# A change to a kernel

A Trainium2 kernel in raw Bass. Each change is traced through the code before it is run; then its result is given, and at the end why.

## The inputs

The reference program's inputs, by name, type and shape:

~~~text
L0_attn_x: float32 [4, 2048, 256]
L0_attn_w_q: float32 [256, 256]
L0_attn_w_k: float32 [256, 256]
L0_attn_w_v: float32 [256, 256]
L0_attn_w_o: float32 [256, 256]
L0_attn_b_o: float32 [256]
L0_ffn_gate_w: float32 [8, 256]
L0_ffn_gate_b: float32 [8]
L0_ffn_w1: float32 [8, 512, 256]
L0_ffn_b1: float32 [8, 512]
L0_ffn_w3: float32 [8, 512, 256]
L0_ffn_b3: float32 [8, 512]
L0_ffn_w2: float32 [8, 256, 256]
L0_ffn_b2: float32 [8, 256]
L0_ffn_sw1: float32 [512, 256]
L0_ffn_sb1: float32 [512]
L0_ffn_sw3: float32 [512, 256]
L0_ffn_sb3: float32 [512]
L0_ffn_sw2: float32 [256, 256]
L0_ffn_sb2: float32 [256]
~~~

## The kernel

This version passes the check below. Parts that the changes do not touch are left out, as marked.

~~~python
from contextlib import ExitStack
import numpy as np
import concourse.bass as bass
from concourse import mybir
P = 128
B, SEQ, D = 4, 2048, 256
T = B * SEQ
H, HD = 16, 16
PREFIX = (224 // 16) ** 2
E, F = 8, 256
KT = D // P
CH = 512
TPC = CH // P
NCH = T // CH
BCH = SEQ // CH
NT = T // P
TEAM = 4
TEAMS = H // TEAM
EPS = 1e-5
ALPHA, LIMIT = 1.702, 7.0
Q_SLOTS = (0, 0, 1)
K_SLOTS = (0, 1, 0)
SROWS = len(Q_SLOTS) * HD
GUARD = 2
KROWS = SROWS + GUARD
STRIP = 64
MASKED = -1.0e38
VA_W = 32
STRIP_W = 32
GREATEST = 3.0e38
ROUTED = 2 * T // CH + E - 1
# ... lines 32 to 34 left out
RW = D + LINE
# ... lines 36 to 52 left out
class Phase:
    def __init__(self, nc, ctx, name):
        self.nc, self.ctx, self.name = nc, ctx, name
        self.sems = []
        ctx.callback(self.end)
    def end(self):
        if self.sems:
            self.nc.clear_and_free_semaphores(self.sems)
            self.nc.all_engine_barrier()
    def sb(self, name, shape, dt=F32):
        return self.ctx.enter_context(self.nc.sbuf_tensor(f"{self.name}_{name}", shape, dt))
    def sb2(self, name, shape, dt=F32):
        return [self.sb(f"{name}{s}", shape, dt) for s in range(2)]
    def ps(self, name, shape):
        return self.ctx.enter_context(self.nc.psum_tensor(f"{self.name}_{name}", shape, F32))
    def sem(self, name):
        self.sems.append(self.nc.alloc_semaphore(f"{self.name}_{name}"))
        return self.sems[-1]
    def sem2(self, name):
        return [self.sem(f"{name}{s}") for s in range(2)]
# ... lines 73 to 99 left out
def bcast(ap, at, shape):
    return ap.unsqueeze(at).broadcast_to(shape)
def chunks_in(ap, count):
    return ap[:, 0:count * TPC * D].rearrange("p (c j d) -> p c j d", c=count, j=TPC)
def build(nc, x, w_attn, w_gate, b_o, gate_b, w_experts, out):
    def dram(name, shape, dt=F32):
        return nc.dram_tensor(name, shape, dt, kind="Internal").ap()
    qk_parts = dram("qk_parts", (NCH, 2, 2, D, CH))
    v_scr = dram("v_scr", (NCH, TEAMS, P, TPC * TEAM * HD))
    guard = dram("guard", (B, TEAMS, TEAM, GUARD, SEQ))
# ... lines 110 to 112 left out
    sums = dram("sums", (T + CH, D))
    rows_in = dram("rows_in", (ROUTED * CH, RW))
    x_ch = x.rearrange("b (c j p) d -> (b c) p j d", j=TPC, p=P)
    out_ch = out.rearrange("b (c p j) d -> (b c) p j d", j=TPC, p=P)
    ctx_ch = ctx_scr.rearrange("(c j p) d -> c p j d", j=TPC, p=P)
# ... lines 118 to 122 left out
    with ExitStack() as whole:
        keep = Phase(nc, whole, "keep")
        ident = keep.sb("ident", [P, P])
        power = keep.sb("power", [P, TPC])
        minus_one = keep.sb("minus_one", [P, TPC])
        heads_of = keep.sb("heads_of", [P, STRIP_W], BF16)
        norms = keep.sb("norms", [P, NCH])
        gw = keep.sb("gw", [P, KT, E])
        tails = keep.sb("tails", [P, NT, TAIL])
        own = keep.sb("own", [P, ROUTED, E])
# ... lines 133 to 136 left out
        x_loaded = [keep.sem(f"rows{b}_loaded") for b in range(RING)]
        w_loaded = keep.sem2("weights_loaded")
        with ExitStack() as first_half:
# ... lines 140 to 147 stand in the diff
                out_bias = out_first.sb("bias", [P, D])
                out_loaded = out_first.sem("loaded")
# ... lines 150 to 156 stand in the diff
                    def load_first(sp):
                        sp.dma_start(first_rows[:, :, 0:D], tok_ch[0]).then_inc(x_loaded[0], 16)
                        sp.dma_start(first_weights[:], w_experts[E]).then_inc(w_loaded[0], 16)
# ... lines 160 to 219 stand in the diff
    dve.wait_ge(stats_done[s], (n + 1) * TPC)
    dve.sem_inc(stats_seen, 1)
    for j in range(TPC):
        nc.vector.bn_aggr(mv[:, j], stats[:, j]).then_inc(mv_done[s], 1)
def inverse_roots(nc, pool, power, s, mv, std, rstd, mv_done, mv_seen, std_done, rstd_done, k):
# ... lines 225 to 228 left out
    nc.gpsimd.tensor_tensor(rstd[s][:], std[s][:], power[:], ALU.pow).then_inc(rstd_done[s], 1)
def offsets(nc, pool, minus_one, s, mv, negated, rstd, shift, negated_done, rstd_done, shift_done, k):
    nc.gpsimd.tensor_tensor(negated[s][:], mv[s][:, :, 0], minus_one[:], ALU.mult).then_inc(negated_done[s], 1)
# ... lines 232 to 234 left out
def transposes(nc, psum, src, ident):
    for k in range(KT):
        for j in range(TPC):
            last = nc.tensor.transpose(psum[:, k, j * P:(j + 1) * P], src[:, j, k * P:(k + 1) * P], ident[:])
    return last
PARTS3 = ((0, 0), (0, 1), (1, 0))
def product(nc, psum, left, right, lsl, rsl):
    steps = [(k, a, b) for k in range(KT) for a, b in PARTS3]
    for i, (k, a, b) in enumerate(steps):
# ... lines 244 to 252 stand in the diff
        mv = ph.sb2("mv", [P, TPC, 2])
        std = ph.sb2("std", [P, TPC])
        rstd = ph.sb2("rstd", [P, TPC])
        negated = ph.sb2("negated", [P, TPC])
        shift = ph.sb2("shift", [P, TPC])
        xt = [[ph.sb(f"xt{s}_{h}", [P, KT, CH], F32R) for h in ("hi", "lo")] for s in range(2)]
        qk = ph.sb2("qk", [P, 2, 4, CH], F32R)
        square = ph.sb("square", [P, 4, CH], BF16)
        va = ph.sb2("va", [P, TEAMS, TPC, TEAM * HD])
        psT = ph.ps("psT", [P, KT, CH])
        psP = [ph.ps(f"psP{i}", [P, 2 * CH]) for i in range(3)]
        x_loaded, x_normed = ph.sem2("x_loaded"), ph.sem2("x_normed")
        stats_done, mv_done = ph.sem2("stats_done"), ph.sem2("mv_done")
        stats_seen, mv_seen = ph.sem("stats_seen"), ph.sem("mv_seen")
        std_done, rstd_done = ph.sem2("std_done"), ph.sem2("rstd_done")
        negated_done, shift_done = ph.sem2("negated_done"), ph.sem2("shift_done")
        turned, xt_done, lo_done = ph.sem2("x_turned"), ph.sem2("xt_hi_done"), ph.sem2("xt_lo_done")
        q_done, v_done = ph.sem2("qk_product_done"), ph.sem2("v_product_done")
# ... lines 271 to 277 stand in the diff
            @block.sync
            def _(sp):
                def load(n, s):
# ... lines 281 to 292 stand in the diff
                        sp.wait_ge(q_lo[s], n * 2 + side + 1)
                        for part in range(2):
                            sp.dma_start(
                                qk_parts[chunk_of(n, s), side, part].rearrange("a (h r) t -> r (a h) t", r=P),
                                qk[s][:, part, 2 * side:2 * side + 2, :].bitcast(F32)).then_inc(qk_stored[s], 16)
                    sp.wait_ge(v_copied[s], n + 1)
                    sp.dma_start(v_scr[chunk_of(n, s)].rearrange("a q p w -> p (a q) w"),
# ... lines 300 to 314 stand in the diff
                    pe.wait_ge(x_normed[s], n * TPC + TPC)
                    if s == 1:
                        pe.wait_ge(lo_done[0], n + 1)
                        pe.wait_ge(bounded[1], n)
                    else:
                        pe.wait_ge(lo_done[1], n)
                        pe.wait_ge(bounded[0], n)
                    transposes(nc, psT, xn[s], ident).then_inc(turned[s], 1)
                def norm_sums(n, s):
                    pe.wait_ge(squared[s], n * 2 + 2)
                    for m in range(4):
                        strip = slice(m * STRIP_W, (m + 1) * STRIP_W)
                        last = nc.tensor.matmul(psT[strip, 0, :], heads_of[:], square[:, m], start=True, stop=True,
                                                skip_group_check=True)
# ... lines 329 to 335 stand in the diff
                            norm_sums(*prv)
                        if s == 1:
                            pe.wait_ge(squared[0], n * 2 + side + 1)
                        else:
                            pe.wait_ge(squared[1], n * 2)
                        for m in range(2):
                            at = (2 * side + m) * P
                            last = product(nc, psP[side][:, m * CH:(m + 1) * CH], wqkv, xt[s],
                                           slice(at, at + P), slice(0, CH))
                        last.then_inc(q_done[s], 1)
                    if nxt is not None:
                        turn(*nxt)
# ... lines 348 to 355 left out
                    if nxt is None:
                        norm_sums(n, s)
                in_pairs(pe, NCH, step)
            @block.scalar
            def _(act):
                def hi(n, s):
                    act.wait_ge(turned[s], n + 1)
                    nc.scalar.activation(xt[s][0][:], psT[:], ACT.Copy).then_inc(xt_done[s], 1)
                def normalize(n, s):
                    act.wait_ge(shift_done[s], n + 1)
                    act.wait_ge(turned[s], n)
# ... lines 367 to 376 stand in the diff
                    prod = [psP[side][:].rearrange("p (m t) -> p m t", m=2) for side in range(2)]
                    for side in range(2):
                        act.wait_ge(q_done[s], n * 2 + side + 1)
                        nc.scalar.activation(qk[s][:, 0, 2 * side:2 * side + 2], prod[side], ACT.Copy)\
                            .then_inc(q_hi[s], 1)
                    if nxt is not None:
                        hi(*nxt)
                    if prv is not None:
                        act.wait_ge(summed[prv[1]], prv[0] + 1)
                    for side in range(2):
                        act.wait_ge(q_lo[s], n * 2 + side + 1)
                        nc.scalar.activation(square[:, 2 * side:2 * side + 2], prod[side], ACT.Square)\
                            .then_inc(squared[s], 1)
                in_pairs(act, NCH, step)
            @block.vector
            def _(dve):
                V = nc.vector
                def measure(n, s):
                    dve.wait_ge(x_loaded[s], n * 16 + 16)
                    dve.wait_ge(shift_done[s], n)
                    stats_of(nc, dve, xin[s], stats[s], mv[s], n, s, stats_done, stats_seen, mv_done)
                def lo(n, s):
                    dve.wait_ge(xt_done[s], n + 1)
                    V.tensor_tensor(xt[s][1][:], psT[:], xt[s][0][:].bitcast(F32), ALU.subtract)\
                        .then_inc(lo_done[s], 1)
                def bound(n, s):
# ... lines 403 to 413 stand in the diff
                        dve.wait_ge(q_hi[s], n * 2 + side + 1)
                        V.tensor_tensor(qk[s][:, 1, 2 * side:2 * side + 2],
                                        psP[side][:].rearrange("p (m t) -> p m t", m=2),
                                        qk[s][:, 0, 2 * side:2 * side + 2].bitcast(F32), ALU.subtract)\
                            .then_inc(q_lo[s], 1)
                    if nxt is not None:
                        lo(*nxt)
                    if after(n):
                        measure(n + 1, s)
                    dve.wait_ge(v_stored[s], n * 16)
                    dve.wait_ge(v_done[s], n + 1)
                    V.tensor_copy(va[s][:], psP[2][:].rearrange("p (j q w) -> p q j w", j=TPC, q=TEAMS)).then_inc(v_copied[s], 1)
                    if nxt is None:
# ... lines 427 to 433 stand in the diff
        row = ph.sb("row", [1, P])
        bounds = ph.sb("bounds", [1, P // 2])
        bound = ph.sb("bound", [1, 1])
        flagf = ph.sb("flagf", [1, 1])
        flag = ph.sb("flag", [1, 1], I32)
        qs = ph.sb("qs", [SROWS, SEQ], F32R)
        ks = ph.sb("ks", [SROWS, SEQ], F32R)
# ... lines 441 to 443 left out
        top = ph.sb("top", [P, SEQ // P])
        minus = ph.sb("minus", [P, SEQ // P])
# ... lines 446 to 448 left out
        zeroed, made = ph.sem("masks_zeroed"), ph.sem("masks_made")
        step, row_turned = ph.sem("bound_steps"), ph.sem("row_turned")
        loaded, scored, tops, negated = (ph.sem(n) for n in ("head_loaded", "scores_ready", "maxima", "negated"))
        minus_turned, cut, stored = (ph.sem(n) for n in ("maxima_turned", "parts_cut", "parts_stored"))
        HEADS = B * H
        QT = SEQ // P
        LOADS = 2 * len(Q_SLOTS)
        def all_heads(eng, head):
            needed = eng.value_load(flag[0:1, 0:1], min_val=0, max_val=1)
            with eng.If(needed > 0):
                with eng.Fori(0, B) as b:
                    with eng.Fori(0, TEAMS) as team:
                        for h in range(TEAM):
# ... lines 462 to 467 stand in the diff
                V = nc.vector
                V.tensor_reduce(greatest[:], norms[:], AX_X, ALU.max).then_inc(step, 1)
                dve.wait_ge(row_turned, 1)
                V.tensor_copy(row[:], pst[0:1, :]).then_inc(step, 1)
                dve.wait_ge(step, 2)
                V.tensor_tensor(bounds[:], row[:, 0:P // 2], row[:, P // 2:], ALU.mult).then_inc(step, 1)
                dve.wait_ge(step, 3)
                V.tensor_reduce(bound[:], bounds[:], AX_X, ALU.max).then_inc(step, 1)
                dve.wait_ge(step, 4)
                V.tensor_scalar(flagf[:], bound[:], SAFE * SAFE * HD, None, ALU.is_gt).then_inc(step, 1)
                dve.wait_ge(step, 5)
                V.tensor_copy(flag[:], flagf[:]).then_inc(step, 1)
            @block.tensor
            def _(pe):
                pe.wait_ge(step, 1)
# ... lines 483 to 495 stand in the diff
                pool.wait_ge(zeroed, 3)
                nc.gpsimd.affine_select(out=identb[:], in_=identb[:], compare_op=ALU.not_equal, fill=1.0,
                                        base=0, pattern=[[-1, P]], channel_multiplier=1).then_inc(made, 1)
                left = PREFIX - P
                nc.gpsimd.affine_select(out=tri[:], in_=tri[:], compare_op=ALU.is_ge, fill=MASKED,
                                        base=0, pattern=[[-1, P]], channel_multiplier=1).then_inc(made, 1)
                nc.gpsimd.affine_select(out=pre[:, left:], in_=pre[:, left:], compare_op=ALU.is_ge, fill=MASKED,
                                        base=-left, pattern=[[-1, P - left]], channel_multiplier=1)\
                    .then_inc(made, 1)
        with nc.Block() as block:
            @block.sync
            def _(sp):
                sp.sem_inc(stored, 1)
                def head(b, team, h, n):
                    sp.wait_ge(scored, n * QT + 1)
                    for side, buf, slots in ((0, qs, Q_SLOTS), (1, ks, K_SLOTS)):
                        for i, p in enumerate(slots):
                            sp.dma_start(
                                buf[i * HD:(i + 1) * HD].bitcast(F32).rearrange("r (c t) -> r c t", c=BCH),
                                qk_parts[bass.ds(b * BCH, BCH), side, p, bass.ds(team * TEAM * HD + h * HD, HD), :]
                                .rearrange("c r t -> r c t")).then_inc(loaded, 16)
                all_heads(sp, head)
            @block.tensor
            def _(pe):
                pe.sem_inc(scored, 1)
                def head(b, team, h, n):
                    pe.wait_ge(loaded, (n + 1) * 16 * LOADS)
                    for t in range(QT):
                        keys = max((t + 1) * P, PREFIX)
                        masked = (t + 1) * P > PREFIX
                        pe.wait_ge(tops, n * QT + t + 1)
                        for c in range(0, keys, CH):
                            end = min(c + CH, keys)
                            diagonal = masked and end == keys
                            last = nc.tensor.matmul(pss[:, c:end], qs[:, t * P:(t + 1) * P], ks[:, c:end],
                                                    start=True, stop=not diagonal)
                            if diagonal:
                                mask = pre if t * P < PREFIX else tri
                                last = nc.tensor.matmul(pss[:, keys - P:keys], identb[:], mask[:],
                                                        start=False, stop=True)
                        last.then_inc(scored, 1)
                    pe.wait_ge(negated, n + 1)
                    nc.tensor.transpose(pst[0:QT, :], minus[:], ident[:]).then_inc(minus_turned, 1)
                all_heads(pe, head)
            @block.vector
            def _(dve):
                V = nc.vector
                dve.sem_inc(tops, 1)
                def head(b, team, h, n):
                    for t in range(QT):
                        keys = max((t + 1) * P, PREFIX)
                        dve.wait_ge(scored, n * QT + t + 2)
                        V.tensor_reduce(top[:, t:t + 1], pss[:, 0:keys], AX_X, ALU.max).then_inc(tops, 1)
                    dve.wait_ge(tops, n * QT + QT + 1)
                    V.tensor_scalar(minus[:], top[:], -1.0, None, ALU.mult).then_inc(negated, 1)
                    dve.wait_ge(minus_turned, n + 1)
                    dve.wait_ge(stored, n * 16 * GUARD + 1)
                    V.tensor_copy(part[:, 0], pst[0:QT, :]).then_inc(cut, 1)
                    dve.wait_ge(cut, n * GUARD + 1)
                    V.tensor_tensor(part[:, 1], pst[0:QT, :], part[:, 0].bitcast(F32), ALU.subtract).then_inc(cut, 1)
                all_heads(dve, head)
            @block.scalar
            def _(act):
                def head(b, team, h, n):
                    act.wait_ge(cut, n * GUARD + GUARD)
                    for g in range(GUARD):
                        act.dma_start(guard[bass.ds(b, 1), bass.ds(team, 1), h, g].rearrange(
                            "a q (t p) -> t (a q p)", p=P), part[:, g].bitcast(F32)).then_inc(stored, 16)
                all_heads(act, head)
# ... lines 565 to 579 left out
HALVES = TEAM // 2
PLACE = 24
SBUFS = 3
PBUFS = 4
# ... lines 584 to 600 left out
for u in RING_UNITS:
    HALF_ORDER += [(u, half) for half in range(HALVES)]
# ... lines 603 to 607 left out
USED_AT = {u: at + 1 for at, u in enumerate(VALUE_ORDER)}
HALF_AT = {uh: e for e, uh in enumerate(HALF_ORDER)}
EXPED_AT = {uh: at + 1 for at, uh in enumerate(uh for uh in HALF_ORDER if not late(uh[0]))}
VECTOR_AT = {uh: at for at, uh in enumerate(uh for uh in HALF_ORDER if late(uh[0]))}
LOG2E = 1.4426950408889634
LOWEST = -126.0
# ... lines 614 to 620 stand in the diff
        ks = ph.sb2("ks", [P, HALVES, SEQ], F32R)
        vin = ph.sb2("vin", [P, SEQ // P, TEAM * HD])
        ones = ph.sb("ones", [GUARD, CH])
        ones_made, ones_set = ph.sem("ones_made"), ph.sem("ones_set")
        first = [ph.sem(f"first_team_loaded{c}") for c in range(BCH)]
        loaded = ph.sem2("heads_loaded")
        FIRST_LOADS = 2 * 2 * len(Q_SLOTS) + 1
        LOADS = 2 * TEAM * len(Q_SLOTS) + 1 + 2
        def load_parts(eng, team, cols, done, side):
            s, b, at = team % 2, team // TEAMS, team % TEAMS * TEAM * HD
            chunks = slice(b * BCH + cols.start, b * BCH + cols.stop)
            width = slice(cols.start * CH, cols.stop * CH)
            for i, part in enumerate((Q_SLOTS, K_SLOTS)[side]):
                rows = qk_parts[chunks, side, part, at:at + TEAM * HD, :].rearrange(
                    "c (g h r) t -> h r g c t", g=HALVES, h=2)
                for h in range(2):
                    to = (qs, ks)[side][s][h * STRIP + i * HD:h * STRIP + (i + 1) * HD, :, width].bitcast(F32)
                    if cols.stop - cols.start == 1:
                        eng.dma_start(to, rows[h, :, :, 0]).then_inc(done, 16)
                    else:
                        for g in range(HALVES):
                            eng.dma_start(to[:, g].rearrange("r (c t) -> r c t", t=CH), rows[h, :, g])\
                                .then_inc(done, 16)
        def load_values(eng, team, cols, done):
            chunks = slice(team // TEAMS * BCH + cols.start, team // TEAMS * BCH + cols.stop)
            eng.dma_start(vin[team % 2][:, cols.start * TPC:cols.stop * TPC].rearrange("p (c j) w -> p c (j w)", j=TPC),
                          v_scr[chunks, team % TEAMS].rearrange("c p w -> p c w")).then_inc(done, 16)
        def load_heads(eng, team, cols, done):
# ... lines 649 to 670 stand in the diff
        frac = ph.sb2("frac", [P, 2, CH])
        poly = ph.sb2("poly", [P, 2, CH])
        osb = ph.sb2("osb", [P, CH])
        rden = ph.sb2("rden", [P, TPC * TEAM])
        cout = ph.sb2("cout", [P, TPC, TEAM * HD])
        tri = ph.sb("tri", [P, P])
        pre = ph.sb("pre", [P, 2 * P])
        ZR = 12
# ... lines 679 to 682 left out
        zeros = ph.sb("zeros", [P, ZR, RW])
# ... lines 684 to 687 left out
        made, filled = ph.sem("masks_made"), ph.sem("masks_filled")
        cleared, placed = ph.sem("values_cleared"), ph.sem("values_placed")
        scored, exped, masked, used = (ph.sem(n) for n in ("scores_ready", "probs_ready", "probs_masked", "probs_used"))
        late_read, late_step, late_done = ph.sem("late_scores_read"), ph.sem2("late_steps"), ph.sem("late_probs_ready")
        o_copied, o_turned = ph.sem("out_copied"), ph.sem("out_turned")
        inverted, c_done = ph.sem("denominators_inverted"), ph.sem("context_done")
        stored = ph.sem2("context_stored")
# ... lines 695 to 712 left out
        def wait_probs_free(eng, u):
            if u in RING_OF:
                if RING_OF[u] >= PBUFS:
                    eng.wait_ge(used, USED_AT[RING_UNITS[RING_OF[u] - PBUFS]])
            elif late(u - NU):
                eng.wait_ge(used, USED_AT[u - NU])
        def wait_probs_ready(eng, u):
            for half in range(HALVES):
                if (u, half) in EXPED_AT:
                    eng.wait_ge(exped, EXPED_AT[u, half])
                else:
                    eng.wait_ge(late_done, VECTOR_AT[u, half] + 1)
        def wait_scores_read(eng, e):
            if e >= 0:
                if HALF_ORDER[e] in EXPED_AT:
# ... lines 728 to 739 stand in the diff
        with nc.Block() as block:
            @block.gpsimd
            def _(pool):
# ... lines 743 to 746 left out
                nc.gpsimd.affine_select(out=pre[:, 0:P + left], in_=pre[:, 0:P + left], compare_op=ALU.is_gt, fill=0.0,
                                        base=left, pattern=[[0, P + left]], channel_multiplier=-1).then_inc(made, 1)
                nc.gpsimd.affine_select(out=pre[:, P + left:], in_=pre[:, P + left:], compare_op=ALU.is_ge,
                                        fill=0.0, base=left, pattern=[[1, P - left]],
                                        channel_multiplier=-1).then_inc(made, 1)
                nc.gpsimd.affine_select(out=tri[:], in_=tri[:], compare_op=ALU.is_ge, fill=0.0,
                                        base=0, pattern=[[1, P]], channel_multiplier=-1).then_inc(made, 1)
                nc.gpsimd.memset(zeros[:], 0.0).then_inc(z_made, 1)
                nc.gpsimd.iota(spare[:], pattern=[[1, ZR]], base=0, channel_multiplier=ZR).then_inc(z_made, 1)
# ... lines 756 to 761 left out
                for s in range(2):
                    pool.wait_ge(stored[s], ALL_TEAMS * BCH // 2 * 16)
            @block.sync
            def _(sp):
# ... lines 766 to 783 left out
                sp.wait_ge(stored[0], ((TEAMS - 1) * BCH // 2 + 1) * 16)
# ... lines 785 to 788 left out
            def _(pe):
                pe.wait_ge(ones_set, 4 * 16)
                def scores(u, halves):
# ... lines 792 to 794 left out
                    if i == 0:
                        pe.wait_ge(loaded[s], loads_by(team) * 16)
                    if team == 0 and blocks[0][0] == 0:
                        pe.wait_ge(first[c], FIRST_LOADS * 16)
                    for half in halves:
                        e = HALF_AT[u, half]
                        wait_scores_read(pe, e - SBUFS)
                        for kt, q0, at in blocks:
                            for h in range(2):
                                rows = slice(h * STRIP, h * STRIP + KROWS)
# ... lines 805 to 809 left out
                def values(u):
# ... lines 811 to 816 left out
                    if blocks[0][0] == 0:
                        pe.wait_ge(placed, c + 1 if team == 0 else BCH + team)
# ... lines 819 to 832 left out
                for r in range(len(RING_UNITS) + TURN):
                    if r < len(RING_UNITS):
                        u = RING_UNITS[r]
                        scores(u, range(HALVES))
# ... lines 837 to 840 left out
                    if 0 <= r - VALUES < len(RING_UNITS):
                        u = RING_UNITS[r - VALUES]
                        values(u)
                        if late_of(u) and u % NU == LATE_USED:
# ... lines 845 to 851 stand in the diff
                    for half in range(HALVES):
                        e = HALF_AT[u, half]
                        act.wait_ge(scored, e + 1)
                        nc.scalar.activation(probs_of(u)[:, half * 2:half * 2 + 2, start:],
                                             pss[e % SBUFS][:, :, start:], ACT.Exp, scale=HD ** -0.5)\
                            .then_inc(exped, 1)
            @block.vector
            def _(dve):
                V = nc.vector
                def place(team, cols):
# ... lines 862 to 864 left out
                    else:
                        dve.wait_ge(loaded[s], loads_by(team) * 16)
                        wait_from_one(dve, used, (team - 1) * NU)
                    tiles = slice(cols.start * TPC, cols.stop * TPC)
                    V.tensor_copy(va[s][:, tiles].rearrange("p t (h w) -> p (t h) w", w=VA_W)[:, :, 1:1 + HD],
                                  vin[s][:, tiles].rearrange("p t (h d) -> p (t h) d", d=HD)).then_inc(placed, 1)
                def clear(s):
                    V.memset(va[s][:], 0.0).then_inc(cleared, 1)
# ... lines 873 to 888 left out
                def power_of(u, half, side, stage):
                    f, p, to = frac[side], poly[side], probs_of(u)[:, half * 2:half * 2 + 2]
# ... lines 891 to 913 left out
                    else:
                        V.scalar_tensor_tensor(to, p[:], 1.0, to, ALU.add, ALU.mult).then_inc(late_done, 1)
# ... lines 916 to 929 left out
                dve.wait_ge(made, 3)
# ... lines 931 to 957 left out
def attention_out(nc, ident, power, minus_one, wo, gw, x_ch, ctx_ch, x1_scr, tok_ch, logits,
                  first_cin, bias, first_loaded):
    with ExitStack() as ctx:
        ph = Phase(nc, ctx, "out")
        cin = [first_cin, ph.sb("cin", [P, TPC, D])]
        xin = ph.sb2("xin", [P, TPC, D])
# ... lines 964 to 1022 left out
            def _(pool):
                def roots(i, c):
                    n, s = divmod(c, 2)
                    inverse_roots(nc, pool, power, s, mv[i], std[i], rstd[i], mv_done[i], mv_seen, std_done[i],
                                  rstd_done[i], n)
                    offsets(nc, pool, minus_one, s, mv[i], negated[i], rstd[i], shift[i], negated_done[i],
                            rstd_done[i], shift_done[i], n)
                for k in range(STEPS):
                    if chunk(k - ADD):
                        roots(1, k - ADD)
                    if chunk(k - PROJECT):
                        roots(0, k - PROJECT)
# ... lines 1035 to 1149 left out
def route(nc, ident, gate_b, logits, tails, own, slot, expert_of, load_first):
    with ExitStack() as ctx:
        ph = Phase(nc, ctx, "route")
# ... lines 1153 to 1166 left out
        before = ph.sb("before", [P, P])
        ones = ph.sb("ones", [P, NT])
# ... lines 1169 to 1177 left out
        base = ph.sb("base", [P, E])
# ... lines 1179 to 1184 left out
        made, zeroed, loaded = ph.sem("made"), ph.sem("zeroed"), ph.sem("loaded")
        step, exped, counted = ph.sem("vector_steps"), ph.sem("exp_done"), ph.sem("counted")
        shift = CH.bit_length() - 1
        with nc.Block() as block:
            @block.sync
            def _(sp):
                sp.dma_start(gb[:], bcast(gate_b, 0, [P, E])).then_inc(loaded, 16)
                load_first(sp)
            @block.gpsimd
            def _(pool):
                nc.gpsimd.memset(ones[:], 1.0).then_inc(made, 1)
                nc.gpsimd.memset(onesq[:], 1.0).then_inc(zeroed, 1)
                nc.gpsimd.iota(lane[:], pattern=[[1, E]], base=0, channel_multiplier=0,
                               allow_small_or_imprecise_dtypes=True).then_inc(made, 1)
                nc.gpsimd.iota(chunk0[:], pattern=[[CH, ROUTED]], base=0, channel_multiplier=0,
                               allow_small_or_imprecise_dtypes=True).then_inc(made, 1)
                nc.gpsimd.memset(past[:, :, 0:1], 1.0).then_inc(made, 1)
                nc.gpsimd.iota(tails[:, :, 0].rearrange("p (c j) -> p c j", j=TPC),
                               pattern=[[CH, NCH], [1, TPC]], base=0, channel_multiplier=TPC,
                               allow_small_or_imprecise_dtypes=True).then_inc(made, 1)
                pool.wait_ge(zeroed, 1)
                nc.gpsimd.affine_select(out=before[:], in_=onesq[:], compare_op=ALU.is_gt, fill=0.0,
                                        base=0, pattern=[[1, P]], channel_multiplier=-1).then_inc(made, 1)
            @block.scalar
            def _(act):
                act.wait_ge(step, 2)
                nc.scalar.activation(ex[:], ex[:], ACT.Exp).then_inc(exped, 1)
            @block.tensor
            def _(pe):
                pe.wait_ge(made, 6)
                pe.wait_ge(step, BOTH_STEP)
                nc.tensor.matmul(psp[:].rearrange("p t e -> p (t e)"), before[:],
                                 both[:].rearrange("p t e -> p (t e)"), start=True, stop=True).then_inc(counted, 1)
                nc.tensor.matmul(pst[:].rearrange("p t e -> p (t e)"), onesq[:],
                                 both[:].rearrange("p t e -> p (t e)"), start=True, stop=True).then_inc(counted, 1)
# ... lines 1220 to 1278 left out
        ph = Phase(nc, ctx, "moe")
        wraw = [first_raw, ph.sb("wraw", [P, WROW])]
        w = [[ph.sb(f"w{s}_{h}", [P, WM], F32R) for h in ("hi", "lo")] for s in range(2)]
        ring = [first_rows] + [ph.sb(f"rows{b}", [P, TPC, RW]) for b in range(1, RING)]
# ... lines 1283 to 1298 left out
        whole = {p: ph.sb(f"acc{p}", [P, 2, TPC, D])[:] for p in range(3)}
        whole.update({4 + i: chunks_in(wraw[i][:], 2) for i in range(2)})
        whole[6] = chunks_in(u[:].rearrange("p f t -> p (f t)"), 2)
# ... lines 1302 to 1319 left out
        w_hi, w_lo, w_bias = (ph.sem2(n) for n in ("weights_hi", "weights_lo", "biases_copied"))
# ... lines 1321 to 1783 left out
~~~

## The check

Each version is built for the chip and then run in the instruction-level simulator with its race detector on. The run must end, and the outputs must be finite and agree with the reference within bounds. A version can fail by a data race, a semaphore race, a deadlock, NaN or inf, wrong values, a read of memory that it has not written, or a refusal by the build. The simulator fills memory that was never written with NaN and refuses most reads of bytes that still belong to an earlier tile. The race detector takes semaphore waits and drains, with what follows from them, as order. Queue order serves between TensorE's matmuls and transposes, except in the row-tile case below; on another engine it does not order a compute instruction's write after an earlier compute instruction's read, whatever the distance. It also counts as data races, when nothing orders them, two engines on one PSUM bank and 32-partition quadrant, reads included; two matmuls from different row tiles of one tiling mode into one bank and quadrant; and two Pool instructions in which different Q7 cores both read or both write the same 16 partitions, the cores being counted from each operand's start partition. A wait on an engine's compute instruction covers its earlier compute instructions. Most reads of SBUF or PSUM bytes last written under another tensor's name are refused, padding included.

## Change 1, to the kernel above

~~~diff
--- before.py
+++ after.py
@@ -140,8 +140,9 @@
             weights = Phase(nc, first_half, "weights")
             wo = [weights.sb(f"wo_{h}", [P, KT, D], F32R) for h in ("hi", "lo")]
             wqkv = [weights.sb(f"wqkv_{h}", [P, KT, 3 * D], F32R) for h in ("hi", "lo")]
-            prepare(nc, ident, power, minus_one, heads_of, wqkv, wo, gw, w_attn, w_gate, guard)
-            project(nc, ident, power, minus_one, heads_of, norms, wqkv, x_ch, qk_parts, v_scr)
+            qk_stored, v_stored = weights.sem2("qk_stored"), weights.sem2("v_stored")
+            project(nc, ident, power, minus_one, heads_of, norms, wqkv, wo, gw, w_attn, w_gate, guard, x_ch,
+                    qk_parts, v_scr, qk_stored, v_stored)
             with ExitStack() as between:
                 out_first = Phase(nc, between, "out_first")
                 out_cin = out_first.sb("cin", [P, TPC, D])
@@ -150,7 +151,7 @@
                 def load_out_first(sp):
                     sp.dma_start(out_bias[:], bcast(b_o, 0, [P, D])).then_inc(out_loaded, 16)
                     sp.dma_start(out_cin[:], ctx_run[0]).then_inc(out_loaded, 16)
-                attend(nc, ident, norms, qk_parts, v_scr, guard, ctx_ch, rows_in, sums, load_out_first)
+                attend(nc, ident, norms, qk_parts, v_scr, guard, qk_stored, v_stored, ctx_ch, rows_in, sums, load_out_first)
                 with nc.psum_tensor("logits", [P, NT, E], F32) as logits:
                     attention_out(nc, ident, power, minus_one, wo, gw, x_run, ctx_run, x1_scr, tok_ch, logits,
                                   out_cin, out_bias, out_loaded)
@@ -160,60 +161,6 @@
                     route(nc, ident, gate_b, logits, tails, own, slot, expert_of, load_first)
         experts(nc, ident, tok_ch, rows_in, rin_ch, sum_ch, sums, w_experts, tails, own, slot, expert_of, x1_scr, out_ch,
                 first_rows, first_weights, x_loaded, w_loaded)
-def prepare(nc, ident, power, minus_one, heads_of, wqkv, wo, gw, w_attn, w_gate, guard):
-    with ExitStack() as ctx:
-        ph = Phase(nc, ctx, "prep")
-        raw = ph.sb("raw", [P, 4, KT, D])
-        zeros = ph.sb("zeros", [P, SEQ // 2])
-        made = ph.sem("constants_made")
-        iz = ph.sem("identity_zeroed")
-        loaded = [ph.sem(f"weight{m}_loaded") for m in range(5)]
-        hi_done = ph.sem("hi_done")
-        lo_done = ph.sem("lo_done")
-        zeroed = ph.sem("scratch_zeroed")
-        parts = [(raw[:, m], [wqkv[h][:, :, m * D:(m + 1) * D] for h in range(2)]) for m in range(3)]
-        parts += [(raw[:, 3], [wo[h][:] for h in range(2)])]
-        with nc.Block() as block:
-            @block.gpsimd
-            def _(pool):
-                nc.gpsimd.memset(ident[:], 0.0).then_inc(iz, 1)
-                nc.gpsimd.memset(power[:], -0.5).then_inc(made, 1)
-                nc.gpsimd.memset(minus_one[:], -1.0).then_inc(made, 1)
-                nc.gpsimd.memset(zeros[:], 0.0).then_inc(made, 1)
-                nc.gpsimd.memset(heads_of[:], 0.0).then_inc(iz, 1)
-                pool.wait_ge(iz, 2)
-                nc.gpsimd.affine_select(out=ident[:], in_=ident[:], compare_op=ALU.not_equal, fill=1.0,
-                                        base=0, pattern=[[-1, P]], channel_multiplier=1).then_inc(made, 1)
-                own = heads_of[:, 0:P // HD]
-                nc.gpsimd.memset(own, 1.0).then_inc(iz, 1)
-                pool.wait_ge(iz, 3)
-                nc.gpsimd.affine_select(out=own, in_=own, compare_op=ALU.is_ge, fill=0.0, base=0,
-                                        pattern=[[-HD, P // HD]], channel_multiplier=1).then_inc(iz, 1)
-                pool.wait_ge(iz, 4)
-                nc.gpsimd.affine_select(out=own, in_=own, compare_op=ALU.is_ge, fill=0.0, base=HD - 1,
-                                        pattern=[[HD, P // HD]], channel_multiplier=-1).then_inc(iz, 1)
-                pool.wait_ge(iz, 5)
-                pool.wait_ge(made, 4)
-                rows = B * H
-                pool.dma_start(guard.rearrange("b q h g (i t) -> (b q h) (g i) t", i=2),
-                               bcast(zeros[0:rows, :], 1, [rows, 2 * GUARD, SEQ // 2])).then_inc(zeroed, 16)
-                pool.wait_ge(zeroed, 16)
-            @block.sync
-            def _(sp):
-                for m in range(4):
-                    sp.dma_start(raw[:, m], w_attn[m]).then_inc(loaded[m], 16)
-                sp.dma_start(gw[:], w_gate).then_inc(loaded[4], 16)
-                sp.wait_ge(loaded[4], 16)
-            @block.scalar
-            def _(act):
-                for m, (whole, cut) in enumerate(parts):
-                    act.wait_ge(loaded[m], 16)
-                    nc.scalar.activation(cut[0], whole, ACT.Copy).then_inc(hi_done, 1)
-            @block.vector
-            def _(dve):
-                for m, (whole, cut) in enumerate(parts):
-                    dve.wait_ge(hi_done, m + 1)
-                    nc.vector.tensor_tensor(cut[1], whole, cut[0].bitcast(F32), ALU.subtract).then_inc(lo_done, 1)
 def stats_of(nc, dve, src, stats, mv, n, s, stats_done, stats_seen, mv_done):
     for j in range(TPC):
         nc.vector.bn_stats(stats[:, j], src[:, j]).then_inc(stats_done[s], 1)
@@ -244,9 +191,19 @@
         last = nc.tensor.matmul(psum, left[a][:, k, lsl], right[b][:, k, rsl],
                                 start=(i == 0), stop=(i == len(steps) - 1))
     return last
-def project(nc, ident, power, minus_one, heads_of, norms, wqkv, x_ch, qk_parts, v_scr):
+def project(nc, ident, power, minus_one, heads_of, norms, wqkv, wo, gw, w_attn, w_gate, guard, x_ch, qk_parts, v_scr,
+            qk_stored, v_stored):
     with ExitStack() as ctx:
         ph = Phase(nc, ctx, "proj")
+        raw = ph.sb("raw", [P, 4, KT, D])
+        zeros = ph.sb("zeros", [P, SEQ // 2])
+        made = ph.sem("constants_made")
+        iz = ph.sem("identity_zeroed")
+        loaded = [ph.sem(f"weight{m}_loaded") for m in range(5)]
+        cut_hi, cut_lo = ph.sem("weights_hi"), ph.sem("weights_lo")
+        zeroed = ph.sem("scratch_zeroed")
+        parts = [(raw[:, m], [wqkv[h][:, :, m * D:(m + 1) * D] for h in range(2)]) for m in range(3)]
+        parts += [(raw[:, 3], [wo[h][:] for h in range(2)])]
         xin = ph.sb2("xin", [P, TPC, D])
         xn = ph.sb2("xn", [P, TPC, D])
         stats = ph.sb2("stats", [P, TPC, 6])
@@ -271,7 +228,6 @@
         q_hi, q_lo = ph.sem2("qk_hi"), ph.sem2("qk_lo")
         v_copied = ph.sem2("v_copied")
         squared, summed, bounded = ph.sem2("squared"), ph.sem2("norms_summed"), ph.sem2("norms_bounded")
-        qk_stored, v_stored = ph.sem2("qk_stored"), ph.sem2("v_stored")
         def after(n):
             return not (isinstance(n, int) and n == NCH // 2 - 1)
         with nc.Block() as block:
@@ -281,12 +237,18 @@
                     sp.wait_ge(x_normed[s], n * TPC)
                     sp.dma_start(xin[s][:], x_ch[chunk_of(n, s)].rearrange("a p j d -> p (a j) d"))\
                         .then_inc(x_loaded[s], 16)
+                def load_weights(which):
+                    for m in which:
+                        sp.dma_start(raw[:, m], w_attn[m]).then_inc(loaded[m], 16)
                 def step(at):
                     n, s = at(0)
                     if not at(-1):
                         load(0, 0)
+                        load_weights(range(3))
                         load(0, 1)
                         load(1, 0)
+                        load_weights(range(3, 4))
+                        sp.dma_start(gw[:], w_gate).then_inc(loaded[4], 16)
                     if at(3):
                         load(*at(3))
                     for side in range(2):
@@ -300,15 +262,37 @@
                                  va[s][:].rearrange("p q j w -> p q (j w)"))\
                         .then_inc(v_stored[s], 16)
                 in_steps(sp, NCH, step)
-                for s in range(2):
-                    sp.wait_ge(qk_stored[s], NCH // 2 * 64)
-                    sp.wait_ge(v_stored[s], NCH // 2 * 16)
+                sp.wait_ge(loaded[4], 16)
             @block.gpsimd
             def _(pool):
+                nc.gpsimd.memset(ident[:], 0.0).then_inc(iz, 1)
+                nc.gpsimd.memset(power[:], -0.5).then_inc(made, 1)
+                nc.gpsimd.memset(minus_one[:], -1.0).then_inc(made, 1)
+                nc.gpsimd.memset(zeros[:], 0.0).then_inc(made, 1)
+                nc.gpsimd.memset(heads_of[:], 0.0).then_inc(iz, 1)
+                pool.wait_ge(iz, 2)
+                nc.gpsimd.affine_select(out=ident[:], in_=ident[:], compare_op=ALU.not_equal, fill=1.0,
+                                        base=0, pattern=[[-1, P]], channel_multiplier=1).then_inc(made, 1)
+                own = heads_of[:, 0:P // HD]
+                nc.gpsimd.memset(own, 1.0).then_inc(iz, 1)
+                pool.wait_ge(iz, 3)
+                nc.gpsimd.affine_select(out=own, in_=own, compare_op=ALU.is_ge, fill=0.0, base=0,
+                                        pattern=[[-HD, P // HD]], channel_multiplier=1).then_inc(iz, 1)
+                pool.wait_ge(iz, 4)
+                nc.gpsimd.affine_select(out=own, in_=own, compare_op=ALU.is_ge, fill=0.0, base=HD - 1,
+                                        pattern=[[HD, P // HD]], channel_multiplier=-1).then_inc(iz, 1)
+                pool.wait_ge(made, 4)
+                def zero_guard():
+                    rows = B * H
+                    pool.dma_start(guard.rearrange("b q h g (i t) -> (b q h) (g i) t", i=2),
+                                   bcast(zeros[0:rows, :], 1, [rows, 2 * GUARD, SEQ // 2])).then_inc(zeroed, 16)
                 def step(n, s, nxt, prv):
                     inverse_roots(nc, pool, power, s, mv, std, rstd, mv_done, mv_seen, std_done, rstd_done, n)
                     offsets(nc, pool, minus_one, s, mv, negated, rstd, shift, negated_done, rstd_done, shift_done, n)
+                    if nxt is None:
+                        zero_guard()
                 in_pairs(pool, NCH, step)
+                pool.wait_ge(zeroed, 16)
             @block.tensor
             def _(pe):
                 def turn(n, s):
@@ -329,7 +313,10 @@
                     last.then_inc(summed[s], 1)
                 def step(n, s, nxt, prv):
                     if prv is None:
+                        pe.wait_ge(made, 4)
+                        pe.wait_ge(iz, 5)
                         turn(0, 0)
+                        pe.wait_ge(cut_lo, 3)
                     pe.wait_ge(lo_done[s], n + 1)
                     for side in range(2):
                         if side == 1 and prv is not None:
@@ -367,10 +354,17 @@
                     for j in range(TPC):
                         nc.scalar.activation(xn[s][:, j], xin[s][:, j], ACT.Identity, bias=shift[s][:, j:j + 1],
                                              scale=rstd[s][:, j:j + 1]).then_inc(x_normed[s], 1)
+                def cut_weights(which):
+                    for m in which:
+                        whole, cut = parts[m]
+                        act.wait_ge(loaded[m], 16)
+                        nc.scalar.activation(cut[0], whole, ACT.Copy).then_inc(cut_hi, 1)
                 def step(n, s, nxt, prv):
                     if prv is None:
+                        cut_weights(range(3))
                         normalize(0, 0)
                         hi(0, 0)
+                        cut_weights(range(3, 4))
                     if nxt is not None:
                         normalize(*nxt)
                     act.wait_ge(qk_stored[s], n * 64)
@@ -403,11 +397,18 @@
                     dve.wait_ge(summed[s], n + 1)
                     V.tensor_reduce(norms[:, bass.ds(n * 2 + s, 1)], psT[:, 0, :], AX_X, ALU.max)\
                         .then_inc(bounded[s], 1)
+                def cut_weights(which):
+                    for m in which:
+                        whole, cut = parts[m]
+                        dve.wait_ge(cut_hi, m + 1)
+                        V.tensor_tensor(cut[1], whole, cut[0].bitcast(F32), ALU.subtract).then_inc(cut_lo, 1)
                 def step(n, s, nxt, prv):
                     if prv is None:
                         measure(0, 0)
+                        cut_weights(range(3))
                         lo(0, 0)
                         measure(0, 1)
+                        cut_weights(range(3, 4))
                     if prv is not None:
                         bound(*prv)
                     for side in range(2):
@@ -427,7 +428,8 @@
                         bound(n, s)
                 in_pairs(dve, NCH, step)
 SAFE = 40.0
-def find_maxima(nc, ident, norms, qk_parts, guard, load_queries, load_keys, fill_ones):
+def find_maxima(nc, ident, norms, qk_parts, guard, qk_stored, v_stored, load_queries, load_keys, load_ones,
+                load_first_guard):
     with ExitStack() as ctx:
         ph = Phase(nc, ctx, "max")
         greatest = ph.sb("greatest", [P, 1])
@@ -462,6 +464,8 @@
                             head(b, team, h, b * H + team * TEAM + h)
                 if eng is nc.scalar:
                     eng.wait_ge(stored, HEADS * 16 * GUARD + 1)
+            if eng is nc.scalar:
+                load_first_guard(eng)
         with nc.Block() as block:
             @block.vector
             def _(dve):
@@ -483,13 +487,19 @@
                 nc.tensor.transpose(pst[0:1, :], greatest[:], ident[:]).then_inc(row_turned, 1)
             @block.sync
             def _(sp):
+                sp.wait_ge(qk_stored[0], 64)
+                sp.wait_ge(v_stored[0], 16)
                 load_queries(sp)
+                for s in range(2):
+                    sp.wait_ge(qk_stored[s], NCH // 2 * 64)
+                    sp.wait_ge(v_stored[s], NCH // 2 * 16)
             @block.scalar
             def _(act):
+                act.wait_ge(qk_stored[0], 64)
                 load_keys(act)
             @block.gpsimd
             def _(pool):
-                fill_ones(pool)
+                load_ones(pool)
                 nc.gpsimd.memset(identb[:], 0.0).then_inc(zeroed, 1)
                 nc.gpsimd.memset(tri[:], 0.0).then_inc(zeroed, 1)
                 nc.gpsimd.memset(pre[:], 0.0).then_inc(zeroed, 1)
@@ -614,7 +624,7 @@
 ROUND = 1.5 * 2.0 ** 23 + 127.0
 POWERS = (-0.6931469775972935, 0.2402224208411893, -0.055507337459397184, 0.009671512697276688, -0.001326472638887228)
 POLY = 10
-def attend(nc, ident, norms, qk_parts, v_scr, guard, ctx_ch, rows_in, sums, load_out_first):
+def attend(nc, ident, norms, qk_parts, v_scr, guard, qk_stored, v_stored, ctx_ch, rows_in, sums, load_out_first):
     with ExitStack() as ctx:
         ph = Phase(nc, ctx, "att")
         qs = ph.sb2("qs", [P, HALVES, SEQ], F32R)
@@ -649,22 +659,29 @@
             load_parts(eng, team, cols, done, 0)
             load_parts(eng, team, cols, done, 1)
             load_values(eng, team, cols, done)
-        def load_ones(sp):
-            sp.wait_ge(ones_made, 1)
+        def load_ones(pool):
+            nc.gpsimd.memset(ones[:], 1.0).then_inc(ones_made, 1)
+            pool.wait_ge(ones_made, 1)
             for s in range(2):
                 for h in range(2):
                     to = h * STRIP + SROWS
-                    sp.dma_start(ks[s][to:to + GUARD].bitcast(F32).rearrange("r g (c t) -> r (g c) t", t=CH),
-                                 bcast(ones[:], 1, [GUARD, HALVES * BCH, CH])).then_inc(ones_set, 16)
+                    pool.dma_start(ks[s][to:to + GUARD].bitcast(F32).rearrange("r g (c t) -> r (g c) t", t=CH),
+                                   bcast(ones[:], 1, [GUARD, HALVES * BCH, CH])).then_inc(ones_set, 16)
         def load_queries(sp):
             load_parts(sp, 0, slice(0, 1), first[0], 0)
             load_values(sp, 0, slice(0, 1), first[0])
-            load_ones(sp)
         def load_keys(act):
             load_parts(act, 0, slice(0, 1), first[0], 1)
-        def fill_ones(pool):
-            nc.gpsimd.memset(ones[:], 1.0).then_inc(ones_made, 1)
-        find_maxima(nc, ident, norms, qk_parts, guard, load_queries, load_keys, fill_ones)
+        def load_guard(eng, team):
+            s, b = team % 2, team // TEAMS
+            rows = guard[b, team % TEAMS].rearrange("(g h) r t -> h r g t", g=HALVES)
+            for h in range(2):
+                to = h * STRIP + SROWS
+                eng.dma_start(qs[s][to:to + GUARD].bitcast(F32), rows[h]).then_inc(loaded[s], 16)
+        def load_first_guard(act):
+            load_guard(act, 0)
+        find_maxima(nc, ident, norms, qk_parts, guard, qk_stored, v_stored, load_queries, load_keys, load_ones,
+                    load_first_guard)
         va = ph.sb2("va", [P, SEQ // P, TEAM * VA_W])
         prob = [ph.sb(f"prob{i}", [P, TEAM, CH]) for i in range(PBUFS)]
         late_prob = ph.sb("late_prob", [P, TEAM, CH])
@@ -728,12 +745,6 @@
                     eng.wait_ge(exped, EXPED_AT[HALF_ORDER[e]])
                 else:
                     eng.wait_ge(late_read, VECTOR_AT[HALF_ORDER[e]] + 1)
-        def load_guard(eng, team):
-            s, b = team % 2, team // TEAMS
-            rows = guard[b, team % TEAMS].rearrange("(g h) r t -> h r g t", g=HALVES)
-            for h in range(2):
-                to = h * STRIP + SROWS
-                eng.dma_start(qs[s][to:to + GUARD].bitcast(F32), rows[h]).then_inc(loaded[s], 16)
         def wait_from_one(eng, sem, n):
             if n > 0:
                 eng.wait_ge(sem, n)
@@ -845,7 +856,6 @@
                             values(late_of(u))
             @block.scalar
             def _(act):
-                load_guard(act, 0)
                 for u in RING_UNITS:
                     wait_probs_free(act, u)
                     start = UNITS[u % NU][2]
~~~

### Trace

1. The hunks in order.
 - `build`: `prepare` is dropped, `qk_stored` and `v_stored` move into `weights`, and `project` and `attend` take more arguments.
 - `prepare` is removed; its `raw`, `zeros`, `made`, `iz`, `loaded`, `parts` and `zeroed` go into `project`, with `cut_hi` and `cut_lo`.
 - SP in `project` loads the weights among the x chunks. The final waits on `qk_stored` and `v_stored` go, and `loaded[4]` is waited.
 - Pool builds the constants, zeroes `guard` at the last step and waits on `zeroed`.
 - PE gains waits on `made`, `iz` and `cut_lo`; ACT and DVE gain `cut_weights`.
 - `find_maxima` gains store waits on SP and ACT, ones loads on Pool and a guard load on ACT.
 - `attend` moves `load_ones` to the Pool queue and `load_guard` for team 0 earlier.

2. Constants. `made` receives power, minus_one, zeros and the ident select, 4 in all. `iz` receives the ident memset, the heads_of memset, the own memset and two selects, 5 in all. PE waits for 4 and 5 before `turn(0, 0)`, so `ident` and `heads_of` are ready. Pool waits for `made` 4 before using `power`. Each in-place select is preceded by a wait on its writer (2, 3, 4). This closes.

3. Could the weights cause a cycle at start? SP issues `load(0, 0)`, weights 0 to 2 and `load(0, 1)`. `load(1, 0)` then waits for `x_normed[0] >= 4`. ACT needs `loaded[0..2]`, already issued, then `shift_done[0]`. DVE runs `measure(0, 0)` first, and Pool makes the shift from it. So x_normed[0] reaches 4, and weight 3 follows. DVE waits for `cut_hi` 1 to 3, which ACT supplies before normalizing. The fourth cut on ACT follows `hi(0, 0)`, which needs only `turned[0]`. DVE does `lo(0, 0)` and `measure(0, 1)` and then waits for `cut_hi` 4. No cycle appears.

4. Are the weight halves ordered with PE? `cut_lo >= 3` means the third subtract is done, and that followed `cut_hi >= 3`. Both halves of `wqkv` are therefore covered. `wo` is read only in `attention_out`, phases and barriers later. `gw` is covered by SP's `loaded[4]` wait.

5. Guard zeroing. `zeros` is written before `made` 4. The DMA goes out in the last step, and Pool waits for `zeroed >= 16` before the block ends. The later `load_first_guard` follows both that and, in the If, `stored >= HEADS * 16 * GUARD + 1`. The DRAM side is ordered. Each guard load adds 16 to `loaded[0]`, two in all, the same number as before the move.

6. DRAM reads of chunk 0. SP waits for `qk_stored[0] >= 64` and `v_stored[0] >= 16`. One chunk gives 2 sides * 2 parts * 16 = 64. ACT's `act.wait_ge(qk_stored[s], n * 64)` keeps the n = 1 stores from being issued until the n = 0 ones are complete, so 64 cannot be a mixture. For `v_stored`, DVE's `dve.wait_ge(v_stored[s], n * 16)` does the same. The read of qk_parts chunk 0 is ordered.

7. What did the removed final waits also protect? The stores read SBUF: `qk[s]` and `va[s]` of phase `proj`. At n = 7 (NCH // 2 - 1) the four stores per s carry `qk_stored[s]` from 448 to 512. No printed wait inside `project` asks for 512; ACT's last is 7 * 64 = 448. `Phase.end` clears only `proj` semaphores and runs an engine barrier. For DMAs the Trainium skill's DMA page says "the ordering a kernel author has is the completion semaphore". The `qk` buffers are released with these reads possibly in flight.

8. Who takes those bytes next? Offsets per partition above `weights`, assuming scoped allocation reuses the space in order:
 - `proj`: raw 8192, zeros 4096, xin 8192, xn 8192, small tiles about 400 and xt 16384, so qk0 begins near 45.5 thousand. At 2*4*512*4 = 16384 each, qk0 and qk1 span about 45500 to 78300. square takes 4096 and va 8192 more.
 - Later: out_first cin 4096 and bias 1024, then qs 2 * 16384 up to 37888. ks0 is 37888 to 54272, ks1 is 54272 to 70656, vin reaches 78848, and ones follows.
 ks0 overlaps qk0, ks1 overlaps qk0 and qk1, and vin0 and vin1 overlap qk1. The overlap is many KiB wide, so padding does not alter it.

9. Is the first write there ordered after the last stores? In `find_maxima` Pool runs `load_ones`: memset `ones`, wait for `ones_made`, then four DMAs into `ks[s][to:to + GUARD]` at partitions 48-49 and 112-113 over the full 16384 bytes. No wait on `qk_stored` stands before them. The n = 7 stores read all 128 partitions of `qk`. The pair write/read shares bytes with no order between them. SP's waits for `NCH // 2 * 64` come after `load_queries` on another engine and gate neither Pool nor ACT.

10. Further cases: ACT's `load_keys` writes ks0 columns of chunk 0 after only `qk_stored[0] >= 64`. For g = 1 this is 37888 + 8192 = 46080 to 48128, inside qk0. SP's value load writes vin0 at 70656, inside qk1, after counts of 64 and 16 only. These are the same fault. The barrier orders engines, and SP passes it having merely issued the stores.

11. Could the end of a Block hold DMAs back? The old code waited explicitly for the stores and for `loaded[4]` before its blocks ended, and out_first loads are deliberately left in flight across phases. The printed lines give no sign of a DMA drain. The allocator's and Block's code are not printed.

12. Forecast: constants, weight cuts, guard and DRAM order hold. The waits moved past the phase boundary leave the last chunk's stores reading released `qk` bytes while ones, keys and values are loaded over them. The race detector should report that unordered pair on any schedule.

Verdict before the run: it fails with a data race (chance of passing: 13 in 100).

### Result

The version failed with a data race.

~~~text
RaceCondition: Single-core race (core 0)
WRITE(att_ks0) without proper synchronization with prior op READ(proj_qk0) that updates weights_qk_stored0 to 464, but this WRITE only waited on weights_qk_stored0 >= 448. Both are SDMA packets (numbered per (queue, engine) ring, over the whole run, in the order their producers registered them): prior is packets on HWDGE queue of SP (qSPDynamicHW) engines 0,1,2,3,4,5,6,7,8,9,10,11,12,13,14,15 (#91 on engine 0); current is packets on HWDGE queue of Activation (qActDynamicHW) engines 0,1,2,3,4,5,6,7,8,9,10,11,12,13,14,15 (#0 on engine 0): different DMA queues, and nothing but a waited semaphore  [cut]
Prior Instruction I-199 :  SP DMACopy wait:S[proj_qk_lo0]>=15 out=[dt.float32@qk_parts_set+7340032:[[512, 128], [65536, 2], [1, 512]]] in=[dt.float32@proj_qk0_set:[[4096, 128], [512, 2], [1, 512]]] queue=qSPDynamicHW mode=Copy oob_is_err=True cce_op=AluOpType.bypass single_packet=False ant_dge_precooked=True  update:S[weights_qk_stored0]+=16
Current Instruction I-1379 : ACT DMACopy wait:S[weights_qk_stored0]>=64 out=[dt.float32@att_ks0_set:[[4096, 16], [2048, 2], [1, 512]]] in=[dt.float32@qk_parts_set+262144:[[512, 16], [16384, 2], [1, 512]]] queue=qActDynamicHW mode=Copy oob_is_err=True cce_op=AluOpType.bypass single_packet=False ant_dge_precooked=True  update:S[att_first_team_loaded0]+=16
~~~

## Trying a fix

Steps 7 and 10 found this: 448 is ACT's last wait, 464 the first n=7 store of `proj_qk0`, and `load_keys` writes `att_ks0` there. The message is cut after "waited semaphore". Restoring the removed final waits before the barrier covers `qk`, `va` and all later writers.

~~~diff
--- before.py
+++ after.py
@@ -263,4 +263,7 @@
                         .then_inc(v_stored[s], 16)
                 in_steps(sp, NCH, step)
+                for s in range(2):
+                    sp.wait_ge(qk_stored[s], NCH // 2 * 64)
+                    sp.wait_ge(v_stored[s], NCH // 2 * 16)
                 sp.wait_ge(loaded[4], 16)
             @block.gpsimd
~~~

SP reaches the barrier only after counts of 512 and 128 per slot, so every store has finished reading before the space passes on. The stores depend on nothing after that barrier, so no cycle arises, and no space is added. The later waits in `find_maxima` stay satisfied because the semaphores belong to `weights`. A second fault in the merged constants, weight cuts or guard load could still show, but their counts close. Chance of passing: 88 in 100.

The patched version passed the check.

The pass confirms that full counts before the barrier close the reported race, and the check finds no further fault; the patched version was not run on a chip. It cures the fault but adds more order than needed: it gives up the overlap of the last stores with the next phase's first loads, and `find_maxima`'s store waits are already met. Full waits before `load_ones`, `load_keys` and `load_queries` are another place, provided that later tiles over `va` wait too.

## Why change 1 failed

A DMA's full completion count shows that its reads are over; for these stores on SP's queue an engine barrier does not, for it passes once they are issued. The reported store and load run on different queues, so no ring order stands between them either. The Trainium skill's DMA page gives the rule. Before the change, SP's waits for `NCH // 2 * 64` and `NCH // 2 * 16` stood ahead of the barrier at the end of `project`, so `qk` and `va` were free for any engine. A chip could store overwritten q/k data (not run).

The trace in hindsight. The forecast was right. Steps 7 to 10 decided it, and step 10 named the ACT write into `ks0` that the message reports. Recounted: 64 per chunk, 448 before the n = 7 stores and 512 after them.

The result settles step 11's doubt for these stores: the end of the block does not wait for SP's outstanding DMAs. Step 8 rested on assumed in-order reuse of the space; the message confirms that `att_ks0` meets `proj_qk0`, not the exact offsets.

Step 9's Pool writes of ones are not named by the message, but would have the same cause. For the `vin0` load, step 10's "These are the same fault" goes too far. That load is on SP's queue, as the stores are, and within one ring a later packet's write comes after an earlier packet's read. It would race only where its packets run on other DMA engines than the reads of the same bytes, which step 10 does not show; both transfers span 128 partitions. In the patched version both follow the barrier that SP reaches after the full counts.

To carry over. When a change moves the completion waits of stores past the release of their SBUF sources, lay out the next phase's tiles in bytes and check that every write there, by a DMA or by an engine's instruction, either misses those sources or is ordered after their reads, for example by the full count, or, for a DMA whose packets follow the reads on the same rings, by ring order.
